# A change to a kernel

A Trainium2 kernel in Tile for eight cores. Each change is traced through the code before it is run; then its result is given, and at the end why.

## The inputs

From the reference program:

~~~python
kernel_name = 'mk_seq_postln_d1_jaxref_r8_02c4b4'
_drawn_inputs = setup_float32
def setup_float32(seed: int=0):
    np.random.seed(seed)
    _w = jnp.asarray
    def _L0_attn_setup():
        import jax, jax.numpy as jnp
        import numpy as np
        DIM = 128
        HEADS = 16
        DIM_HEAD = DIM // HEADS
        LATENT = DIM // 4
        SCALE = DIM_HEAD ** (-0.5)
        key = jax.random.key(0)
        ks = jax.random.split(key, 8)
        B, S = (2, 256)
        init = lambda k, shape, fan_in: jax.random.normal(k, shape, jnp.float32) * fan_in ** (-0.5)
        return {'x': jax.random.normal(ks[0], (B, S, DIM), jnp.float32), 'Wq': init(ks[1], (DIM, DIM), DIM), 'bq': jnp.zeros((DIM,), jnp.float32), 'Wl': init(ks[2], (DIM, LATENT), DIM), 'bl': jnp.zeros((LATENT,), jnp.float32), 'Wk': init(ks[3], (LATENT, DIM), LATENT), 'bk': jnp.zeros((DIM,), jnp.float32), 'Wv': init(ks[4], (LATENT, DIM), LATENT), 'bv': jnp.zeros((DIM,), jnp.float32), 'Wo': init(ks[5], (DIM, DIM), DIM), 'bo': jnp.zeros((DIM,), jnp.float32)}
    _L0_attn_in = _L0_attn_setup()
    def _L0_ffn_setup():
        import jax, jax.numpy as jnp
        import numpy as np
        B, L, H, E, FF, C = (4, 256, 128, 8, 512, 2)
        key = jax.random.key(0)
        ks = jax.random.split(key, 6)
        s = 0.02
        return {'x': jax.random.normal(ks[0], (B, L, H), dtype=jnp.float32), 'Wg': jax.random.normal(ks[1], (H, E), dtype=jnp.float32) * s, 'W1': jax.random.normal(ks[2], (E, H, FF), dtype=jnp.float32) * s, 'b1': jnp.zeros((E, FF), dtype=jnp.float32), 'W2': jax.random.normal(ks[3], (E, FF, H), dtype=jnp.float32) * s, 'b2': jnp.zeros((E, H), dtype=jnp.float32)}
    _L0_ffn_in = _L0_ffn_setup()
    _d = {'L0_attn_x': _L0_attn_in['x'], 'L0_attn_Wq': _L0_attn_in['Wq'], 'L0_attn_bq': _L0_attn_in['bq'], 'L0_attn_Wl': _L0_attn_in['Wl'], 'L0_attn_bl': _L0_attn_in['bl'], 'L0_attn_Wk': _L0_attn_in['Wk'], 'L0_attn_bk': _L0_attn_in['bk'], 'L0_attn_Wv': _L0_attn_in['Wv'], 'L0_attn_bv': _L0_attn_in['bv'], 'L0_attn_Wo': _L0_attn_in['Wo'], 'L0_attn_bo': _L0_attn_in['bo'], 'L0_ffn_Wg': _L0_ffn_in['Wg'], 'L0_ffn_W1': _L0_ffn_in['W1'], 'L0_ffn_b1': _L0_ffn_in['b1'], 'L0_ffn_W2': _L0_ffn_in['W2'], 'L0_ffn_b2': _L0_ffn_in['b2']}
    _x0 = _d['L0_attn_x']
    _d['L0_attn_x'] = jax.random.normal(jax.random.fold_in(jax.random.key(0), 1), (16, 256, 128), dtype=_x0.dtype)
    del _x0
    return _d
def setup_float32(seed=0):
    import zlib
    import numpy as np
    out = dict(_drawn_inputs(seed))
    spreads = {'L0_attn_bq': (0.0, 0.436),
     'L0_attn_bl': (0.0, 0.1),
     'L0_attn_bk': (0.0, 0.8),
     'L0_attn_bv': (0.0, 0.1),
     'L0_attn_bo': (0.0, 0.1),
     'L0_ffn_b1': (0.0, 0.427),
     'L0_ffn_b2': (0.0, 0.1)}
    factors = {}
    for name, (base, spread) in spreads.items():
        noise = np.random.default_rng([zlib.crc32(name.encode()), seed]).standard_normal(out[name].shape)
        drawn = base * np.exp(spread * noise) if base else spread * noise
        out[name] = jnp.asarray(drawn.astype(out[name].dtype))
    for name, factor in factors.items():
        out[name] = (out[name] * factor).astype(out[name].dtype)
    return out
def setup_inputs():
    return {k: jnp.asarray(v).astype(jnp.bfloat16) for k, v in setup_float32(0).items()}
~~~

## The kernel

This version passes the check below. Lines that stand in the diff are not repeated here, as marked.

~~~python
import numpy as np
import ml_dtypes
import concourse.bass as bass
from concourse import mybir
BF16 = mybir.dt.bfloat16
FP16 = mybir.dt.float16
F32 = mybir.dt.float32
ALU = mybir.AluOpType
ACTF = mybir.ActivationFunctionType
AX = mybir.AxisListType
ET = mybir.EngineType
DIM = 128
NH = 16
DH = 8
LAT = 32
E = 8
FF = 512
K_SEL = 1024
EPS = 1e-5
SCALE = DH ** -0.5
NCAND = 16
NITER = 6
GROUPS = [list(range(8))]
def input_shard_spec():
    return {"L0_attn_x": (("core_a", "core_b", "hbm"), None, None)}
def _consts():
    p = np.arange(128)
    ident = np.eye(128, dtype=np.float32)
    cbf = ident.astype(ml_dtypes.bfloat16)
    cols = []
# ... lines 31 to 40 stand in the diff
    return cbf, np.ascontiguousarray(cf), c16
def kernel(tc, ins, outs):
    nc = tc.nc
    out = outs[0]
    x_d = ins["L0_attn_x"]
    cbf_np, cf_np, c16_np = _consts()
    cbf_d = nc.inline_tensor(cbf_np, name="k_cbf")
    cf_d = nc.inline_tensor(cf_np, name="k_cf")
# ... lines 49 to 63 stand in the diff
            wl = wp.tile([128, LAT], BF16, name="wl")
            wq = wp.tile([128, 128], BF16, name="wq")
            wk = wp.tile([LAT + 1, 128], BF16, name="wk")
            wv = wp.tile([LAT + 1, 128], BF16, name="wv")
            bl = wp.tile([1, LAT], BF16, name="bl")
            bq = wp.tile([1, 128], BF16, name="bq")
            bo = wp.tile([1, 128], BF16, name="bo")
            wo = wp.tile([128, 128], BF16, name="wo")
            cf = wp.tile([128, NCF], F32, name="cf")
            m16 = wp.tile([128, NCAND], FP16, name="m16")
            wg = wp.tile([128, E], BF16, name="wg")
            wg0 = wp.tile([128, E], BF16, name="wg0")
# ... lines 76 to 86 stand in the diff
            nc.scalar.dma_start(out=cbf[:], in_=cbf_d[:, :])
            nc.sync.dma_start(out=wl[:], in_=ins["L0_attn_Wl"][:, :])
            nc.scalar.dma_start(out=wq[:], in_=ins["L0_attn_Wq"][:, :])
            nc.sync.dma_start(out=wk[0:LAT, :], in_=ins["L0_attn_Wk"][:, :])
            nc.sync.dma_start(out=cf[:], in_=cf_d[:, :])
            nc.scalar.dma_start(out=wv[0:LAT, :], in_=ins["L0_attn_Wv"][:, :])
            xload(nc.sync, 1)
            nc.gpsimd.dma_start(out=bl[:], in_=ins["L0_attn_bl"][:].unsqueeze(0))
            nc.gpsimd.dma_start(out=bq[:], in_=ins["L0_attn_bq"][:].unsqueeze(0))
# ... lines 96 to 165 stand in the diff
                v_ps = smp.tile([128, 2, 128], F32, name="v_ps", tag=tag)
                for i in range(2):
                    t = 2 * b + i
                    nc.tensor.matmul(v_ps[:, i, :], lhsT=latT[:, t * 128:(t + 1) * 128], rhs=wv[:],
                                     start=True, stop=True)
                nc.vector.tensor_copy(vaug[:, 2 * b:2 * b + 2, :, 0:DH],
                                      v_ps[:].rearrange("p t (h d) -> p t h d", h=NH))
            UNITS = [(b, jb, rp, vp) for b in range(2) for jb in range(2) for vp in range(2) for rp in range(2)]
# ... lines 174 to 187 stand in the diff
                nc.scalar.activation(pt[:], s_tiles.pop(g)[:], ACTF.Exp, scale=SCALE)
            def pvmul(g):
                b, jb, rp, vp = UNITS[g]
                blk = 2 * b + jb
                first = g % 8 == 0
                if first:
                    pvs[b] = smp.tile([128, 2, NH, DH + 1], F32, name="pv", tag="B" if b == 0 else "A")
                pv, pt = pvs[b], p_tiles.pop(g)
                for ri in range(2):
                    for vi in range(2):
                        h = 4 * (2 * rp + ri) + 2 * vp + vi
                        for ib in range(2):
                            nc.tensor.matmul(pv[:, ib, h, :], lhsT=pt[:, ri, vi, ib * 128:(ib + 1) * 128],
                                             rhs=vaug[:, blk, h, :], start=first, stop=(jb == 1),
                                             skip_group_check=True)
                            first = False
            ats, ys, mvs, rss = {}, {}, {}, {}
            def att_norm(b):
                pv = pvs.pop(b)
                rec = kp.tile([128, 2, NH], F32, name="rec")
                nc.vector.reciprocal(rec[:], pv[:, :, :, DH])
                at = kp.tile([128, 2, 128], BF16, name="at")
# ... lines 210 to 215 stand in the diff
                    nc.tensor.transpose(aT_ps[:, i, :], ats[b][:, i, :], ident)
# ... lines 217 to 230 stand in the diff
                for i in range(2):
                    nc.vector.bn_stats(st[:, i, :], src[:, i, :])
                for i in range(2):
                    nc.vector.bn_aggr(mv[:, i, :], st[:, i, :])
                ve = kp.tile([128, 2], F32, name="ve")
                nc.vector.tensor_scalar(ve[:], mv[:, :, 1], EPS, None, op0=ALU.add)
# ... lines 237 to 244 stand in the diff
                                            rss[b][:, i:i + 1], op0=ALU.subtract, op1=ALU.mult)
            def att_h(b):
                for i in range(2):
                    nc.vector.tensor_scalar(h_sb[:, 2 * b + i, :], ys[b][:, i, :], mvs[b][:, i, 0:1],
                                            rss[b][:, i:i + 1], op0=ALU.subtract, op1=ALU.mult)
            def ht_T(b, tag):
                hT_ps = smp.tile([128, 2, 128], BF16, name="hT_ps", tag=tag)
                for i in range(2):
                    nc.tensor.transpose(hT_ps[:, i, :], ht[:, 2 * b + i, :], ident)
                nc.vector.tensor_copy(hT[:, 2 * b:2 * b + 2, :], hT_ps[:])
            hTf = hT[:].rearrange("p t k -> p (t k)")
            def logits(b, tag):
                l_ps = smp.tile([128, 256], F32, name="l_ps", tag=tag)
                nc.tensor.matmul(l_ps[:], lhsT=wgr[:].rearrange("p e c -> p (e c)"), rhs=hTf[:, tok(b)],
                                 start=True, stop=True)
                nc.vector.tensor_copy(a2a_in[:, tok(b)], l_ps[:])
            lt = wp.tile([128, 4, E], F32, name="lt")
            def logits_T(b, tag):
                lt_ps = smp.tile([128, 2, E], F32, name="lt_ps", tag=tag)
                for i in range(2):
                    t = 2 * b + i
                    nc.tensor.matmul(lt_ps[:, i, :], lhsT=a2a_in[:, t * 128:(t + 1) * 128],
                                     rhs=identf.rearrange("p (e c) -> p e c", c=NCAND)[:, :, 0],
                                     start=True, stop=True)
                nc.vector.tensor_copy(lt[:, 2 * b:2 * b + 2, :], lt_ps[:])
            wgp = wp.tile([128, E], BF16, name="wgp")
            wgr = wp.tile([128, E, NCAND], BF16, name="wgr")
            w1p = wp.tile([128, E, FF], BF16, name="w1p")
# ... lines 273 to 280 stand in the diff
                nc.vector.tensor_mul(sq[:], wg[:], wg[:])
                nrm_ps = smp.tile([128, E], F32, name="nrm_ps", tag=tag)
                nc.tensor.matmul(nrm_ps[:], lhsT=onesb[:], rhs=sq[:], start=True, stop=True)
# ... lines 284 to 362 stand in the diff
                                 start=True, stop=True)
# ... lines 364 to 504 stand in the diff
~~~

## The check

Each version is built for the chip and then run in the instruction-level simulator with its race detector on. The run must end, and the outputs must be finite and agree with the reference within bounds. A version can fail by a data race, a semaphore race, a deadlock, NaN or inf, wrong values, a read of memory that it has not written, or a refusal by the build. The simulator fills memory that was never written with NaN and refuses most reads of bytes that still belong to an earlier tile. Tile gives a tile its slot at its first write; tiles of one tag take their slots in the order in which the code first writes them, while other ready work may be reordered; a deadlock over slots is found when the kernel is built.

## Change 1, to the kernel above

~~~diff
--- before.py
+++ after.py
@@ -31,10 +31,12 @@
     for v in range(4):
         cols.append(((p % 32) // 8 == v).astype(np.float32))
     c = p % NCAND
+    offs = [2.0 * (c + 1) / 17.0 ** (i + 1) for i in range(NITER)] + [np.zeros(128)]
+    cols.append(offs[0] - 1.0)
     for i in range(NITER):
-        cols.append(2.0 * (c + 1) / 17.0 ** (i + 1))
+        cols.append(offs[i + 1] - offs[i])
     for i in range(NITER):
-        cols.append(np.full(128, 2.0 / 17.0 ** (i + 1)))
+        cols += [np.full(128, 2.0 / 17.0 ** (i + 1))] * NCAND
     cf = np.stack(cols, axis=1).astype(np.float32)
     cf = np.concatenate([cf, ident], axis=1).astype(np.float32)
     c16 = (p[:, None] % NCAND == np.arange(NCAND)[None, :]).astype(np.float16)
@@ -49,15 +51,15 @@
     c16_d = nc.inline_tensor(c16_np, name="k_c16")
     NCF = cf_np.shape[1]
     with tc.sbuf_pool(name="w", bufs=1) as wp, tc.sbuf_pool(name="work", bufs=4) as kp, \
-            tc.psum_pool(name="big", bufs=3) as bigp, tc.psum_pool(name="small", bufs=1) as smp, \
-            tc.manual_schedule(engines={ET.PE, ET.Activation, ET.DVE, ET.Pool, ET.SP}):
+            tc.psum_pool(name="small", bufs=1) as smp, tc.manual_schedule(engines={ET.PE, ET.Activation, ET.DVE, ET.Pool, ET.SP}):
         a2a_in = wp.tile([128, 512], F32, name="a2a_in")
         a2a_out = wp.tile([128, 512], F32, name="a2a_out")
         tau_all = wp.tile([1, 8, 1], F32, name="tau_all")
-        o_mine = wp.tile([128, 4, 128], BF16, name="o_mine")
-        o_all = wp.tile([128, 8, 512], BF16, name="o_all")
-        with tc.collective(replica_groups=GROUPS, shared_outs=[a2a_out[:], tau_all[:], o_all[:]], sems=3) as cc:
-            s_a2a, s_tau, s_out = cc.sems
+        o_mine = [wp.tile([128, 2, 128], BF16, name=f"o_mine{b}") for b in range(2)]
+        o_all = [wp.tile([128, 8, 256], BF16, name=f"o_all{b}") for b in range(2)]
+        with tc.collective(replica_groups=GROUPS, shared_outs=[a2a_out[:], tau_all[:], o_all[0][:], o_all[1][:]],
+                           sems=4) as cc:
+            s_a2a, s_tau, *s_out = cc.sems
             x_sb = wp.tile([128, 4, 128], BF16, name="x_sb")
             cbf = wp.tile([128, 128], BF16, name="cbf")
             ident = cbf[:, 0:128]
@@ -76,11 +78,14 @@
             w1 = wp.tile([128, E, FF], BF16, name="w1")
             w10 = wp.tile([128, E, FF], BF16, name="w10")
             w2 = wp.tile([128, E, 4, 128], BF16, name="w2")
-            b2b = wp.tile([128, E, 128], BF16, name="b2b")
+            b2z = wp.tile([32, 4, 128], BF16, name="b2z")
             dum = wp.tile([1, 8], F32, name="dum")
-            ones_row = wp.tile([1, 256], BF16, name="ones_row")
+            onesb = wp.tile([128, 128], BF16, name="onesb")
+            ones256 = onesb[0:1, :].unsqueeze(1).broadcast_to([1, 2, 128])
+            km = wp.tile([128, 2, 4, 256], BF16, name="km")
+            nc.vector.memset(onesb[:], 1.0)
             nc.vector.memset(dum[:], 0.0)
-            nc.vector.memset(ones_row[:], 1.0)
+            nc.vector.memset(km[:, 0], 0.0)
             def xload(eng, b):
                 eng.dma_start(out=x_sb[:, 2 * b:2 * b + 2, :], in_=x_d[b].rearrange("(p i) d -> p i d", i=2))
             xload(nc.sync, 0)
@@ -96,70 +101,79 @@
             nc.gpsimd.dma_start(out=wk[LAT:LAT + 1, :], in_=ins["L0_attn_bk"][:].unsqueeze(0))
             nc.gpsimd.dma_start(out=wv[LAT:LAT + 1, :], in_=ins["L0_attn_bv"][:].unsqueeze(0))
             vmask = cf[:, 0:4]
-            offc = cf[:, 4:4 + NITER]
-            stepc = cf[:, 4 + NITER:4 + 2 * NITER]
-            identf = cf[:, 4 + 2 * NITER:4 + 2 * NITER + 128]
+            C0 = 4
+            C1 = C0 + 1 + NITER
+            C2 = C1 + NITER * NCAND
+            identf = cf[:, C2:C2 + 128]
             nc.scalar.activation(dum[:], dum[:], ACTF.Exp)
+            ones_f = wp.tile([1, 128], F32, name="ones_f")
+            mhalf = wp.tile([128, 4], F32, name="mhalf")
+            half = wp.tile([128, 1], F32, name="half")
+            latT = wp.tile([LAT + 1, 512], BF16, name="latT")
+            vaug = wp.tile([128, 4, NH, DH + 1], BF16, name="vaug")
+            ht = wp.tile([128, 4, 128], BF16, name="ht")
+            nc.vector.memset(latT[LAT:LAT + 1, :], 1.0)
+            nc.vector.memset(vaug[:, :, :, DH:DH + 1], 1.0)
+            nc.vector.memset(ht[:, :, 0:1], 1.0)
+            nc.gpsimd.memset(mhalf[:], -0.5)
+            nc.gpsimd.memset(half[:], 0.5)
+            nc.gpsimd.memset(km[:, 1], 0.0)
+            nc.gpsimd.memset(ones_f[:], 1.0)
+            nc.gpsimd.memset(b2z[:], 0.0)
+            nc.gpsimd.memset(w10[0:1, :, :], 0.0)
             nc.sync.dma_start(out=wo[:], in_=ins["L0_attn_Wo"][:, :])
             nc.sync.dma_start(out=bo[:], in_=ins["L0_attn_bo"][:].unsqueeze(0))
             nc.sync.dma_start(out=m16[:], in_=c16_d[:, :])
             nc.sync.dma_start(out=wg[:], in_=ins["L0_ffn_Wg"][:, :])
             nc.sync.dma_start(out=wg0[:], in_=ins["L0_ffn_Wg"][0:1, :].broadcast_to([128, E]))
             W1 = ins["L0_ffn_W1"]
+            nc.sync.dma_start(out=w1[0:1, :, :], in_=ins["L0_ffn_b1"][:, :].unsqueeze(0))
             for g in range(2):
                 es = slice(4 * g, 4 * g + 4)
-                nc.sync.dma_start(out=w1[:, es, :], in_=W1[es].rearrange("e h f -> h e f"))
-                nc.sync.dma_start(out=w10[:, es, :],
-                                  in_=W1[es, 0:1, :].rearrange("e h f -> h e f").broadcast_to([128, 4, FF]))
+                nc.sync.dma_start(out=w1[1:128, es, :], in_=W1[es, 1:128, :].rearrange("e h f -> h e f"))
+                nc.sync.dma_start(out=w10[1:128, es, :],
+                                  in_=W1[es, 0:1, :].rearrange("e h f -> h e f").broadcast_to([127, 4, FF]))
             for g in range(2):
                 es = slice(4 * g, 4 * g + 4)
                 nc.sync.dma_start(out=w2[:, es], in_=ins["L0_ffn_W2"][es].rearrange("e (c p) h -> p e c h", p=128))
-            nc.sync.dma_start(out=b2b[:], in_=ins["L0_ffn_b2"][:, :].unsqueeze(0).broadcast_to([128, E, 128]))
-            ones_f = wp.tile([1, 128], F32, name="ones_f")
-            mhalf = wp.tile([128, 4], F32, name="mhalf")
-            half = wp.tile([128, 1], F32, name="half")
-            onesb = wp.tile([128, 128], BF16, name="onesb")
-            latT = wp.tile([LAT + 1, 512], BF16, name="latT")
-            vaug = wp.tile([128, 4, NH, DH + 1], BF16, name="vaug")
-            ht = wp.tile([128, 4, 128], BF16, name="ht")
-            nc.vector.memset(latT[LAT:LAT + 1, :], 1.0)
-            nc.vector.memset(vaug[:], 1.0)
-            nc.vector.memset(ht[:, :, 0:1], 1.0)
-            nc.vector.memset(ones_f[:], 1.0)
-            nc.vector.memset(mhalf[:], -0.5)
-            nc.vector.memset(half[:], 0.5)
-            nc.vector.memset(onesb[:], 1.0)
+            for t in range(4):
+                nc.sync.dma_start(out=b2z[8 * t:8 * t + 8, t, :], in_=ins["L0_ffn_b2"][:, :])
             xT = wp.tile([128, 512], BF16, name="xT")
             qT = wp.tile([128, 512], BF16, name="qT")
-            kT = wp.tile([128, 512], BF16, name="kT")
             qm = wp.tile([128, 2, 4, 256], BF16, name="qm")
             h_sb = wp.tile([128, 4, 128], BF16, name="h_sb")
             hT = wp.tile([128, 4, 128], BF16, name="hT")
             def tok(b):
                 return slice(b * 256, (b + 1) * 256)
+            def warm(n, tag):
+                w_ps = smp.tile([128, 128], F32, name="w_ps", tag=tag)
+                for _ in range(n):
+                    nc.tensor.matmul(w_ps[:], lhsT=onesb[:], rhs=onesb[:], start=True, stop=True)
             def proj_x(b, tag):
                 t_ps = smp.tile([128, 256], BF16, name="t_ps", tag=tag)
                 for i in range(2):
                     nc.tensor.transpose(t_ps[:, i * 128:(i + 1) * 128], x_sb[:, 2 * b + i, :], ident)
                 nc.vector.tensor_copy(xT[:, tok(b)], t_ps[:])
-            def proj_lat(b, tag, eng):
+            def proj_lat(b, tag):
                 lat_ps = smp.tile([LAT, 256], F32, name="lat_ps", tag=tag)
                 nc.tensor.matmul(lat_ps[:], lhsT=wl[:], rhs=xT[:, tok(b)], start=True, stop=False)
-                nc.tensor.matmul(lat_ps[:], lhsT=bl[:], rhs=ones_row[:], start=False, stop=True)
-                if eng is nc.scalar:
-                    nc.scalar.copy(latT[0:LAT, tok(b)], lat_ps[:])
-                else:
-                    nc.vector.tensor_copy(latT[0:LAT, tok(b)], lat_ps[:])
+                nc.tensor.matmul(lat_ps[:], lhsT=bl[:], rhs=ones256, start=False, stop=True)
+                nc.vector.tensor_copy(latT[0:LAT, tok(b)], lat_ps[:])
             def proj_q(b, dst, eng):
                 nc.tensor.matmul(dst, lhsT=wq[:], rhs=xT[:, tok(b)], start=True, stop=False)
-                nc.tensor.matmul(dst, lhsT=bq[:], rhs=ones_row[:], start=False, stop=True)
+                nc.tensor.matmul(dst, lhsT=bq[:], rhs=ones256, start=False, stop=True)
                 if eng is nc.scalar:
                     nc.scalar.copy(qT[:, tok(b)], dst)
                 else:
                     nc.vector.tensor_copy(qT[:, tok(b)], dst)
             def proj_k(b, dst):
                 nc.tensor.matmul(dst, lhsT=wk[:], rhs=latT[:, tok(b)], start=True, stop=True)
-                nc.vector.tensor_copy(kT[:, tok(b)], dst)
+            def rows_k(b, src, r, eng):
+                rows = slice(32 * r, 32 * r + 32)
+                if eng is nc.scalar:
+                    nc.scalar.copy(km[rows, b, r, :], src[rows, :])
+                else:
+                    nc.vector.tensor_copy(km[rows, b, r, :], src[rows, :])
             def mask_q(b, v):
                 nc.vector.tensor_scalar(qm[:, b, v, :], qT[:, tok(b)], vmask[:, v:v + 1], None, op0=ALU.mult)
             def proj_v(b, tag):
@@ -174,14 +188,11 @@
             s_tiles, p_tiles, pvs = {}, {}, {}
             def scores(g):
                 b, jb, rp, vp = UNITS[g]
-                blk = 2 * b + jb
                 s_ps = bigp.tile([128, 2, 2, 256], F32, name="s_ps", tag="bg")
                 s_tiles[g] = s_ps
                 for ri in range(2):
-                    r = 2 * rp + ri
-                    rows = slice(32 * r, 32 * r + 32)
-                    nc.tensor.matmul(s_ps[:, ri], lhsT=kT[rows, blk * 128:(blk + 1) * 128],
-                                     rhs=qm[rows, b, 2 * vp:2 * vp + 2, :], start=True, stop=True)
+                    nc.tensor.matmul(s_ps[:, ri], lhsT=km[:, b, 2 * rp + ri, jb * 128:(jb + 1) * 128],
+                                     rhs=qm[:, b, 2 * vp:2 * vp + 2, :], start=True, stop=True)
             def expo(g):
                 pt = kp.tile([128, 2, 2, 256], BF16, name="pt")
                 p_tiles[g] = pt
@@ -210,6 +221,14 @@
                 nc.vector.tensor_tensor(at[:].rearrange("p i (h d) -> p i h d", h=NH), pv[:, :, :, 0:DH],
                                         rec[:].unsqueeze(3).broadcast_to([128, 2, NH, DH]), op=ALU.mult)
                 ats[b] = at
+            def att_res(b, tag):
+                y_ps = smp.tile([128, 2, 128], F32, name="y_ps", tag=tag)
+                ys[b] = y_ps
+                for i in range(2):
+                    nc.tensor.matmul(y_ps[:, i, :], lhsT=ident, rhs=x_sb[:, 2 * b + i, :], start=(i == 0), stop=False,
+                                     skip_group_check=True)
+                    nc.tensor.matmul(y_ps[:, i, :], lhsT=onesb[0:1, :], rhs=bo[:], start=False, stop=False,
+                                     skip_group_check=True)
             def att_T(b, tag):
                 aT_ps = smp.tile([128, 2, 128], BF16, name="aT_ps", tag=tag)
                 for i in range(2):
@@ -217,14 +236,11 @@
                 aT = kp.tile([128, 2, 128], BF16, name="aT")
                 nc.vector.tensor_copy(aT[:], aT_ps[:])
                 ats[b] = aT
-            def att_out(b, tag):
-                y_ps = smp.tile([128, 2, 128], F32, name="y_ps", tag=tag)
-                ys[b] = y_ps
+            def att_out(b):
                 aT = ats.pop(b)
                 for i in range(2):
-                    nc.tensor.matmul(y_ps[:, i, :], lhsT=ident, rhs=x_sb[:, 2 * b + i, :], start=True, stop=False)
-                    nc.tensor.matmul(y_ps[:, i, :], lhsT=ones_row[:, 0:128], rhs=bo[:], start=False, stop=False)
-                    nc.tensor.matmul(y_ps[:, i, :], lhsT=aT[:, i, :], rhs=wo[:], start=False, stop=True)
+                    nc.tensor.matmul(ys[b][:, i, :], lhsT=aT[:, i, :], rhs=wo[:], start=False, stop=True,
+                                     skip_group_check=True)
             def ln_stats(src, key):
                 st = kp.tile([128, 2, 6], F32, name="st")
                 mv = kp.tile([128, 2, 2], F32, name="mv")
@@ -237,8 +253,6 @@
                 rs = kp.tile([128, 2], F32, name="rs")
                 nc.gpsimd.tensor_tensor(rs[:], ve[:], mhalf[:, 0:2], op=ALU.pow)
                 mvs[key], rss[key] = mv, rs
-            def att_ln(b):
-                ln_stats(ys[b], b)
             def att_ht(b):
                 for i in range(2):
                     nc.vector.tensor_scalar(ht[:, 2 * b + i, 1:128], ys[b][:, i, 1:128], mvs[b][:, i, 0:1],
@@ -273,8 +287,8 @@
             sq = wp.tile([128, E], BF16, name="sq")
             bnd2 = wp.tile([128, 1], F32, name="bnd2")
             bnd = wp.tile([128, 1], F32, name="bnd")
-            off = wp.tile([128, NITER], F32, name="off")
-            step = wp.tile([128, NITER], F32, name="step")
+            off = wp.tile([128, 1 + NITER], F32, name="off")
+            stp = wp.tile([128, NITER, NCAND + 1], F32, name="stp")
             def prep_gate(tag):
                 nc.vector.tensor_sub(wgp[:], wg[:], wg0[:])
                 nc.vector.tensor_copy(wgr[:], wgp[:].unsqueeze(2).broadcast_to([128, E, NCAND]))
@@ -284,79 +298,80 @@
                 nc.vector.tensor_reduce(bnd2[:], nrm_ps[:], axis=AX.X, op=ALU.max)
                 nc.vector.tensor_scalar(bnd2[:], bnd2[:], 128.0 * 1.05, 1e-12, op0=ALU.mult, op1=ALU.add)
                 nc.gpsimd.tensor_tensor(bnd[:], bnd2[:], half[:], op=ALU.pow)
-                nc.vector.tensor_scalar(off[:], offc, bnd[:], None, op0=ALU.mult)
-                nc.vector.tensor_scalar(step[:], stepc, bnd[:], None, op0=ALU.mult)
+            def prep_steps():
+                nc.vector.tensor_scalar(off[:], cf[:, C0:C1], bnd[:], None, op0=ALU.mult)
+                nc.vector.tensor_scalar(stp[:, :, 0:NCAND], cf[:, C1:C2].rearrange("p (i c) -> p i c", c=NCAND),
+                                        bnd[:], None, op0=ALU.mult)
             def prep_w1(e):
                 nc.vector.tensor_sub(w1p[:, e, :], w1[:, e, :], w10[:, e, :])
             FU = [(b, e) for b in range(2) for e in range(E)]
-            u_tiles, h_tiles = {}, {}
+            u_tiles, h_tiles, y2s = {}, {}, {}
             ysb = wp.tile([128, E, 4, 128], BF16, name="ysb")
-            def ffn1(f):
+            def ffn1(f, half_):
                 b, e = FU[f]
-                u_ps = bigp.tile([128, 4, 256], F32, name="u_ps", tag="bg")
-                u_tiles[f] = u_ps
-                for c in range(4):
-                    nc.tensor.matmul(u_ps[:, c, :], lhsT=w1p[:, e, c * 128:(c + 1) * 128], rhs=hTf[:, tok(b)],
+                if half_ == 0:
+                    u_tiles[f] = fp.tile([128, 4, 256], F32, name="u_ps", tag="u")
+                for c in (2 * half_, 2 * half_ + 1):
+                    nc.tensor.matmul(u_tiles[f][:, c, :], lhsT=w1p[:, e, c * 128:(c + 1) * 128], rhs=hTf[:, tok(b)],
                                      start=True, stop=True)
             def gelu(f):
                 hid = kp.tile([128, 4, 256], BF16, name="hid")
                 h_tiles[f] = hid
                 nc.scalar.activation(hid[:], u_tiles.pop(f)[:], ACTF.Gelu)
-            y2s = {}
-            def ffn2(f, tag):
+            def ffn2(f, i):
                 b, e = FU[f]
-                hid = h_tiles.pop(f)
-                y2 = smp.tile([128, 2, 128], F32, name="y2", tag=tag)
-                y2s[f] = y2
-                for i in range(2):
-                    for c in range(4):
-                        nc.tensor.matmul(y2[:, i, :], lhsT=hid[:, c, i * 128:(i + 1) * 128], rhs=w2[:, e, c, :],
-                                         start=(c == 0), stop=(c == 3))
+                if i == 0:
+                    y2s[f] = fp.tile([128, 2, 128], F32, name="y2", tag="y2")
+                hid = h_tiles[f]
+                for c in range(4):
+                    nc.tensor.matmul(y2s[f][:, i, :], lhsT=hid[:, c, i * 128:(i + 1) * 128], rhs=w2[:, e, c, :],
+                                     start=(c == 0), stop=(c == 3))
             def ffn_ev(f):
                 b, e = FU[f]
-                nc.vector.tensor_tensor(ysb[:, e, 2 * b:2 * b + 2, :], y2s.pop(f)[:],
-                                        b2b[:, e, :].unsqueeze(1).broadcast_to([128, 2, 128]), op=ALU.add)
+                y2 = y2s.pop(f)
+                if f in GATED:
+                    for i in range(2):
+                        nc.vector.tensor_scalar(ysb[:, e, 2 * b + i, :], y2[:, i, :], gb[:, 2 * b + i, e:e + 1], None,
+                                                op0=ALU.mult)
+                elif f % 4 == 3:
+                    nc.scalar.copy(ysb[:, e, 2 * b:2 * b + 2, :], y2[:])
+                else:
+                    nc.vector.tensor_copy(ysb[:, e, 2 * b:2 * b + 2, :], y2[:])
             cmp = wp.tile([128, 512], FP16, name="cmp")
             srch = {}
             def search_init():
-                lo = kp.tile([128, 1], F32, name="lo")
-                nc.vector.tensor_scalar(lo[:], bnd[:], -1.0, None, op0=ALU.mult)
-                cand = kp.tile([128, 1], F32, name="cand")
-                nc.vector.tensor_add(cand[:], lo[:], off[:, 0:1])
-                srch["lo"], srch["cand"] = lo, cand
+                n_ps = smp.tile([128, NCAND + 1], F32, name="n_ps", tag="B")
+                nc.vector.memset(n_ps[:, NCAND:NCAND + 1], 1e9)
+                srch["n"] = n_ps
+                srch["cand"] = off[:, 0:1]
             def search_count(it):
                 cnt = kp.tile([128, 1], FP16, name="cnt")
                 with nc.allow_low_precision(reason="counts up to 512 are exact in fp16"):
-                    nc.vector.tensor_scalar(cmp[:], a2a_out[:], srch["cand"][:], 0.0, op0=ALU.is_ge, op1=ALU.add,
+                    nc.vector.tensor_scalar(cmp[:], a2a_out[:], srch["cand"], 0.0, op0=ALU.is_ge, op1=ALU.add,
                                             accum_out=cnt[:])
-                n_ps = smp.tile([128, NCAND], F32, name="n_ps", tag="A")
-                nc.tensor.matmul(n_ps[:], lhsT=cnt[:].broadcast_to([128, 128]), rhs=m16[:], start=True, stop=True)
-                srch["n"] = n_ps
-                if it + 1 < NITER:
-                    base = kp.tile([128, 1], F32, name="base")
-                    nc.vector.tensor_add(base[:], srch["lo"][:], off[:, it + 1:it + 2])
-                    srch["base"] = base
+                srch["cnt"] = cnt
+                nc.vector.tensor_add(stp[:, it, NCAND:NCAND + 1], srch["cand"], off[:, it + 1:it + 2])
+            def search_sum(it):
+                nc.tensor.matmul(srch["n"][:, 0:NCAND], lhsT=srch["cnt"][:].broadcast_to([128, 128]), rhs=m16[:],
+                                 start=True, stop=True)
             def search_update(it):
-                ge = kp.tile([128, NCAND], F32, name="ge")
-                nn = kp.tile([128, 1], F32, name="nn")
-                nc.vector.tensor_scalar(ge[:], srch["n"][:], float(K_SEL) - 0.5, 0.0, op0=ALU.is_ge, op1=ALU.add,
-                                        accum_out=nn[:])
-                if it + 1 < NITER:
-                    cand = kp.tile([128, 1], F32, name="cand")
-                    nc.vector.scalar_tensor_tensor(cand[:], nn[:], step[:, it:it + 1], srch["base"][:],
-                                                   op0=ALU.mult, op1=ALU.add)
-                    srch["cand"] = cand
-                nlo = kp.tile([128, 1], F32, name="lo")
-                nc.vector.scalar_tensor_tensor(nlo[:], nn[:], step[:, it:it + 1], srch["lo"][:],
-                                               op0=ALU.mult, op1=ALU.add)
-                srch["lo"] = nlo
+                ge = kp.tile([128, NCAND + 1], F32, name="ge")
+                cand = kp.tile([128, 1], F32, name="cand")
+                nc.vector.scalar_tensor_tensor(ge[:], srch["n"][:], float(K_SEL) - 0.5, stp[:, it, :],
+                                               op0=ALU.is_ge, op1=ALU.mult, accum_out=cand[:])
+                srch["cand"] = cand[:]
             def search_send():
-                inc = cc.remote_dma_broadcast_einops(tau_all[:], srch["lo"][0:1, :], remote_sem=s_tau,
+                inc = cc.remote_dma_broadcast_einops(tau_all[:], srch["cand"][0:1, :], remote_sem=s_tau,
                                                      repeat="R p f -> S p R f")
                 cc.wait_inc(s_tau, inc, acquire=[tau_all[:]])
             sg = wp.tile([128, 4, E], F32, name="sg")
             gb = wp.tile([128, 4, E], F32, name="gb")
+            gbh = wp.tile([128, 4, E], BF16, name="gbh")
+            gT = wp.tile([32, 128], BF16, name="gT")
             zs = {}
+            def gate_sig():
+                nc.scalar.activation(sg[:], lt[:], ACTF.Tanh, scale=0.5)
+                nc.vector.tensor_scalar(sg[:], sg[:], 0.5, 0.5, op0=ALU.mult, op1=ALU.add)
             def gates():
                 tb_ps = smp.tile([128, E], F32, name="tb_ps", tag="A")
                 nc.tensor.matmul(tb_ps[:], lhsT=ones_f[:], rhs=tau_all[:].rearrange("p r f -> p (r f)"),
@@ -364,141 +379,192 @@
                 gm = wp.tile([128, 4, E], F32, name="gm")
                 nc.vector.tensor_tensor(gm[:], lt[:], tb_ps[:].unsqueeze(1).broadcast_to([128, 4, E]), op=ALU.is_ge)
                 nc.vector.tensor_tensor(gb[:], gm[:], sg[:], op=ALU.mult)
-            def gate_sig():
-                nc.scalar.activation(sg[:], lt[:], ACTF.Tanh, scale=0.5)
-                nc.vector.tensor_scalar(sg[:], sg[:], 0.5, 0.5, op0=ALU.mult, op1=ALU.add)
+                nc.vector.tensor_copy(gbh[:], gb[:])
+            def gates_T():
+                gT_ps = smp.tile([32, 128], BF16, name="gT_ps", tag="A")
+                nc.tensor.transpose(gT_ps[:], gbh[:].rearrange("p t e -> p (t e)"), ident)
+                nc.vector.tensor_copy(gT[:], gT_ps[:])
             dgs = {}
-            def diag(b, eng):
-                for i in range(2):
-                    t = 2 * b + i
-                    dg = kp.tile([128, E, 128], BF16, name="dg")
-                    dgs[t] = dg
-                    for e in range(E):
-                        if e < 6:
-                            nc.vector.tensor_scalar(dg[:, e, :], ident, gb[:, t, e:e + 1], None, op0=ALU.mult)
-                        else:
-                            nc.scalar.activation(dg[:, e, :], ident, ACTF.Copy, scale=gb[:, t, e:e + 1])
-            def combine(b, tag):
+            def diag(t, e, eng):
+                dg = dgp.tile([128, 128], BF16, name="dg", tag=f"dg{t}_{e}")
+                dgs[t, e] = dg
+                if eng == "v":
+                    nc.vector.tensor_scalar(dg[:], ident, gb[:, t, e:e + 1], None, op0=ALU.mult)
+                elif eng == "p":
+                    nc.gpsimd.tensor_scalar(dg[:], ident, gb[:, t, e:e + 1], 1.0, op0=ALU.mult, op1=ALU.mult)
+                else:
+                    nc.scalar.activation(dg[:], ident, ACTF.Copy, scale=gb[:, t, e:e + 1])
+            def comb_start(b, tag):
                 z_ps = smp.tile([128, 2, 128], F32, name="z_ps", tag=tag)
                 zs[b] = z_ps
                 for i in range(2):
                     t = 2 * b + i
-                    nc.tensor.matmul(z_ps[:, i, :], lhsT=ident, rhs=h_sb[:, t, :], start=True, stop=False)
-                    for e in range(E):
-                        nc.tensor.matmul(z_ps[:, i, :], lhsT=dgs[t][:, e, :], rhs=ysb[:, e, t, :], start=False,
-                                         stop=(e == E - 1))
+                    nc.tensor.matmul(z_ps[:, i, :], lhsT=ident, rhs=h_sb[:, t, :], start=(i == 0), stop=False,
+                                     skip_group_check=True)
+                    nc.tensor.matmul(z_ps[:, i, :], lhsT=gT[:], rhs=b2z[:, t, :], start=False, stop=False,
+                                     skip_group_check=True)
+            def comb(b, i, e, last):
+                t = 2 * b + i
+                lhsT = ident if 8 * b + e in GATED else dgs[t, e][:]
+                nc.tensor.matmul(zs[b][:, i, :], lhsT=lhsT, rhs=ysb[:, e, t, :], start=False, stop=last,
+                                 skip_group_check=True)
             def final(b):
                 z = zs[b]
                 ln_stats(z, 2 + b)
                 for i in range(2):
-                    nc.vector.tensor_scalar(o_mine[:, 2 * b + i, :], z[:, i, :], mvs[2 + b][:, i, 0:1],
+                    nc.vector.tensor_scalar(o_mine[b][:, i, :], z[:, i, :], mvs[2 + b][:, i, 0:1],
                                             rss[2 + b][:, i:i + 1], op0=ALU.subtract, op1=ALU.mult)
-            proj_x(0, "A")
-            qk0 = bigp.tile([128, 2, 512], F32, name="qk0", tag="bg")
-            proj_lat(0, "B", nc.vector)
-            proj_q(0, qk0[:, 0, 0:256], nc.scalar)
-            proj_k(0, qk0[:, 1, 0:256])
-            mask_q(0, 0)
-            mask_q(0, 1)
-            scores(0)
-            scores(1)
-            mask_q(0, 2)
-            mask_q(0, 3)
-            proj_v(0, "A")
-            def prep1(g):
-                if g == 0:
-                    proj_x(1, "A")
-                elif g == 1:
-                    proj_lat(1, "A", nc.vector)
-                elif g == 2:
-                    qk1 = smp.tile([128, 2, 256], F32, name="qk1", tag="A")
-                    proj_q(1, qk1[:, 0, :], nc.vector)
-                    proj_k(1, qk1[:, 1, :])
-                elif g == 3:
-                    for v in range(4):
-                        mask_q(1, v)
-                    proj_v(1, "A")
-                elif g == 4:
-                    prep_gate("A")
-                elif g == 8:
-                    att_norm(0)
-                    for e in range(2):
-                        prep_w1(e)
-                elif g == 9:
-                    att_T(0, "B")
-                elif g == 10:
-                    att_out(0, "B")
-                    att_ln(0)
-                    prep_w1(2)
-                    prep_w1(3)
-                    att_ht(0)
-                    att_h(0)
-                elif g == 13:
-                    ht_T(0, "B")
-                elif g == 14:
-                    logits(0, "B")
-                    for e in range(4, E):
-                        prep_w1(e)
-                elif g == 15:
-                    logits_T(0, "B")
-            for g in range(16):
-                expo(g)
-                if g + 2 < 16:
-                    scores(g + 2)
-                if g < 15:
+                inc = cc.remote_dma_broadcast_einops(o_all[b][:], o_mine[b][:].rearrange("p t h -> p (t h)"),
+                                                     remote_sem=s_out[b], repeat="R p f -> S p R f")
+                cc.wait_inc(s_out[b], inc, acquire=[o_all[b][:]])
+            with tc.psum_pool(name="big", bufs=3) as bigp:
+                warm(18, "B")
+                proj_x(0, "A")
+                q0 = bigp.tile([128, 256], F32, name="q0", tag="bg")
+                k0 = bigp.tile([128, 256], F32, name="k0", tag="bg")
+                warm(4, "B")
+                proj_lat(0, "A")
+                proj_q(0, q0[:], nc.scalar)
+                warm(3, "B")
+                proj_k(0, k0[:])
+                mask_q(0, 0)
+                mask_q(0, 1)
+                rows_k(0, k0, 0, nc.vector)
+                rows_k(0, k0, 1, nc.scalar)
+                warm(4, "B")
+                scores(0)
+                rows_k(0, k0, 2, nc.vector)
+                rows_k(0, k0, 3, nc.vector)
+                proj_v(0, "A")
+                scores(1)
+                mask_q(0, 2)
+                mask_q(0, 3)
+                def side(g):
+                    if g == 0:
+                        proj_x(1, "A")
+                    elif g == 1:
+                        proj_lat(1, "A")
+                    elif g == 2:
+                        q1 = smp.tile([128, 256], F32, name="q1", tag="A")
+                        proj_q(1, q1[:], nc.vector)
+                        for v in range(4):
+                            mask_q(1, v)
+                    elif g == 3:
+                        k1 = smp.tile([128, 256], F32, name="k1", tag="A")
+                        proj_k(1, k1[:])
+                        for r in range(4):
+                            rows_k(1, k1, r, nc.vector)
+                    elif g == 4:
+                        proj_v(1, "A")
+                    elif g == 5:
+                        prep_gate("A")
+                    elif g == 6:
+                        prep_steps()
+                        for e in range(2):
+                            prep_w1(e)
+                    elif g == 7:
+                        att_res(0, "A")
+                        att_norm(0)
+                    elif g == 8:
+                        att_T(0, "B")
+                        prep_w1(2)
+                    elif g == 9:
+                        att_out(0)
+                        ln_stats(ys[0], 0)
+                        prep_w1(3)
+                        att_ht(0)
+                        att_h(0)
+                        for e in range(4, 6):
+                            prep_w1(e)
+                    elif g == 12:
+                        ht_T(0, "B")
+                    elif g == 13:
+                        logits(0, "B")
+                        for e in range(6, 8):
+                            prep_w1(e)
+                    elif g == 14:
+                        logits_T(0, "B")
+                for g in range(16):
+                    expo(g)
+                    if g + 2 < 16:
+                        scores(g + 2)
                     pvmul(g)
-                prep1(g)
-                if g == 3:
-                    pass
-            nc.gpsimd.dma_start(out=w1p[0:1, :, :], in_=ins["L0_ffn_b1"][:, :].unsqueeze(0))
-            ffn1(0)
-            pvmul(15)
-            att_norm(1)
-            nc.scalar.activation(dum[:], dum[:], ACTF.Gelu)
-            ffn1(1)
-            att_T(1, "A")
-            def tail1(f):
-                if f == 0:
-                    att_out(1, "A")
-                    att_ln(1)
-                    att_ht(1)
-                elif f == 2:
-                    ht_T(1, "B")
-                    logits(1, "B")
-                    att_h(1)
+                    side(g)
+            with tc.psum_pool(name="ffn", bufs=2, reuse_waits="tile") as fp, tc.sbuf_pool(name="dgp", bufs=1) as dgp:
+                nc.scalar.activation(dum[:], dum[:], ACTF.Gelu)
+                GATED = {14, 15}
+                ev = []
+                def at(t, fn, *a):
+                    ev.append((t, len(ev), fn, a))
+                T0, TF = 2.2, 1.06
+                at(0, att_res, 1, "B")
+                at(0, att_norm, 1)
+                at(0.1, ffn1, 0, 0)
+                at(0.35, ffn1, 0, 1)
+                at(0.6, ffn1, 1, 0)
+                at(0.85, ffn1, 1, 1)
+                at(1.0, att_T, 1, "A")
+                at(1.6, att_out, 1)
+                at(2.0, ln_stats, ys, 1)
+                at(3.4, att_ht, 1)
+                at(4.1, ht_T, 1, "A")
+                at(4.6, att_h, 1)
+                at(4.55, logits, 1, "A")
+                def send_logits():
                     inc = cc.remote_dma_broadcast_einops(a2a_out[:], a2a_in[:], remote_sem=s_a2a,
                                                          rearrange="R (S c) f -> S (R c) f")
                     cc.wait_inc(s_a2a, inc, acquire=[a2a_out[:]])
-                elif f == 3:
-                    logits_T(1, "A")
-                    search_init()
-                elif f == 4:
-                    gate_sig()
-            for f in range(16):
-                gelu(f)
-                if f + 2 < 16:
-                    ffn1(f + 2)
-                tail1(f)
-                if 5 <= f < 5 + NITER:
-                    search_count(f - 5)
-                ffn2(f, "B")
-                ffn_ev(f)
-                if 5 <= f < 5 + NITER:
-                    search_update(f - 5)
-                if f == 4 + NITER:
-                    search_send()
-                if f == 14:
-                    gates()
-                    diag(0, None)
-                    combine(0, "A")
-            final(0)
-            diag(1, None)
-            combine(1, "B")
-            final(1)
-            inc = cc.remote_dma_broadcast_einops(o_all[:], o_mine[:].rearrange("p t h -> p (t h)"), remote_sem=s_out,
-                                                 repeat="R p f -> S p R f")
-            cc.wait_inc(s_out, inc, acquire=[o_all[:]])
-        ov = out[:, :, :].rearrange("(r b) (p i) d -> p r b (i d)", r=8, b=2, i=2)
-        oa = o_all[:].rearrange("p r (b f) -> p r b f", b=2)
-        for r in range(4):
-            (nc.sync if r % 2 == 0 else nc.scalar).dma_start(out=ov[:, 2 * r:2 * r + 2], in_=oa[:, 2 * r:2 * r + 2])
+                at(5.2, send_logits)
+                at(5.5, logits_T, 1, "A")
+                at(5.3, search_init)
+                at(7.5, gate_sig)
+                TS, TI = 6.8, 1.5
+                for it in range(NITER):
+                    at(TS + TI * it, search_count, it)
+                    at(TS + TI * it + .72, search_sum, it)
+                    at(TS + TI * it + 1.15, search_update, it)
+                TE = TS + TI * NITER
+                at(TE, search_send)
+                TG = TE + 1.4
+                at(TG, gates)
+                at(TG + .5, gates_T)
+                for f in range(16):
+                    base = T0 + TF * f
+                    at(base - 1.0, gelu, f)
+                    if f + 2 < 16:
+                        at(base, ffn1, f + 2, 0)
+                        at(base + .26, ffn1, f + 2, 1)
+                    at(base + .53, ffn2, f, 0)
+                    at(base + .79, ffn2, f, 1)
+                    at(base + 1.25, ffn_ev, f)
+                def diags(b, n):
+                    k = 0
+                    for e in range(E):
+                        if 8 * b + e in GATED:
+                            continue
+                        for i in range(2):
+                            diag(2 * b + i, e, "vvpv"[k % 4] if b == 0 else "vvav"[k % 4])
+                            k += 1
+                def combine(b):
+                    for e in range(E):
+                        for i in range(2):
+                            comb(b, i, e, e == E - 1)
+                at(TG + .6, diags, 0, 0)
+                at(TG + 1.0, comb_start, 0, "A")
+                at(TG + 1.5, combine, 0)
+                TZ = T0 + TF * 16 + .5
+                at(max(TG + 2.6, TZ - 1.5), diags, 1, 0)
+                at(max(TG + 3, TZ), final, 0)
+                at(max(TG + 3.1, TZ), comb_start, 1, "B")
+                at(max(TG + 3.5, TZ + .1), combine, 1)
+                at(max(TG + 4.5, TZ + 1), final, 1)
+                ev.sort(key=lambda q: (q[0], q[1]))
+                for _, _, fn, a in ev:
+                    if fn is ln_stats:
+                        a = (a[0][a[1]], a[1])
+                    fn(*a)
+        ov = out[:, :, :].rearrange("(r b) (p i) d -> b p r (i d)", r=8, b=2, i=2)
+        for b in range(2):
+            for r in range(2):
+                (nc.sync if r % 2 == 0 else nc.scalar).dma_start(out=ov[b][:, 4 * r:4 * r + 4],
+                                                                 in_=o_all[b][:, 4 * r:4 * r + 4])
~~~

### Trace

**Step 1. Hunks in order.**
- `_consts`: 1+6 offset-difference columns, then 6×16 step columns, then ident.
- Pools: `big` is no longer opened at the top; `o_mine` and `o_all` are split by b; four semaphores replace three.
- `b2b` becomes `b2z` [32,4,128]; `ones_row` becomes `onesb` and the view `ones256`; `km` replaces `kT`, with memsets on DVE and Pool.
- Row 0 of `w1` takes b1, and row 0 of `w10` is zeroed.
- `warm`, `rows_k` and `scores` (K=128 contraction) are new or altered.
- `att_res` is split out of `att_out`; `y_ps` is now first written in `att_res`.
- `off`/`stp` and the search are rewritten; `n_ps` gets 17 columns and lives in tag "B".
- ffn1/ffn2 go in halves in a new PSUM pool `ffn`; `GATED`, `gates_T`, per-expert `diag` and `comb` are new.
- The body becomes `side(g)` in a 16-trip loop, then a sorted event list; the output goes out in two halves.

**Step 2. Constant columns.** `C0 = 4`, `C1 = 4+1+6 = 11`, `C2 = 11+96 = 107`, and identf is `cf[:, 107:235]`. The columns are appended as 4 vmask, 1, 6, 96, which matches.

**Step 3. Search arithmetic.** `off[:,0]` is (offs0−1)·bnd, that is lo plus the first offset. At trip it, `stp[:, it, 16]` = cand + (offs[it+1]−offs[it])·bnd, that is lo + offs[it+1]·bnd. The update multiplies (n ≥ 1023.5) by step for 16 columns, and column 16 holds 1e9, so its product is the base. If `accum_out` sums, cand = base + nn·step; at it=5 offs[6] is zero, so cand is the new lo. The accumulator's reduction for this instruction is not shown. The `start=True` matmul over columns 0–15 clears written bits, not data (the Trainium skill, PSUM page), so 1e9 in column 16 survives.

**Step 4. PSUM totals.** `small` has tags A and B, one bank each. `big` has three slots of 4 KiB, 6 banks. Total 8. Later, `ffn` has u 2×2 banks and y2 2×1 bank, 6 again. It fits.

**Step 5. km and scores.** Are the rows outside block r zero? `nc.vector.memset(km[:, 0], 0.0)` and `nc.gpsimd.memset(km[:, 1], 0.0)` write them, and `rows_k` fills only rows 32r to 32r+31 of plane r. `scores(0)` reads planes 0,1 and masks 0,1; `scores(1)` (rp=1, vp=0) reads planes 2,3; all are written above their reads. `scores(8)` is issued in trip g=6, after side(2) and side(3) wrote the b=1 halves. The product equals the former 32-row one.

**Step 6. Slots of "bg".** q0, k0, s0 take the three slots; s1 follows q0, whose reader is the ACT copy to qT; s2 follows k0, whose last reader is `rows_k(0, k0, 3, ...)`. No reader stands behind its waiter.

**Step 7. Tags A and B through the attention loop.** Tag B: the warm tiles have no readers and end; then pv for b=0 from `pvmul(0)`. Tag A by trip: t_ps at g=0, lat_ps at 1, q1 at 2, k1 at 3, v_ps at 4, nrm_ps at 5, nothing at 6. Each is evacuated by DVE in its own trip. At g=7:
`att_res(0, "A")`
`att_norm(0)`
`att_res` allocates `y_ps` in tag A, sets `ys[0] = y_ps` and writes it on PE with two matmuls per half, `stop=False`.

**Step 8. Trip g=8.** Who takes tag A next? The loop body is `expo(g)`, `scores(g + 2)`, `pvmul(g)`, `side(g)`. With g=8, UNITS[8] has b=1, `first = g % 8 == 0` is true, and the unchanged line runs:
`pvs[b] = smp.tile([128, 2, NH, DH + 1], F32, name="pv", tag="B" if b == 0 else "A")`
So pv for b=1 also wants tag A, and `smp` has `bufs=1`. The first matmul of `pvmul(8)` needs `y_ps` of b=0 released.

**Step 9. When is `y_ps` of b=0 released?** Its remaining accessors are `att_out(0)` on PE (`nc.tensor.matmul(ys[b][:, i, :], lhsT=aT[:, i, :], ...)`), then `ln_stats(ys[0], 0)`, `att_ht(0)` and `att_h(0)` on DVE. All are called at `g == 9`. `att_out` reads aT, which comes from `att_T(0, "B")`, called in side(8). Both `att_T` and `att_out` are PE work written after `pvmul(8)`.

**Step 10. Could PE run them first?** Data alone would allow it: `att_T(0)` needs only `att_norm(0)` and tag B, which att_norm frees. But the kernel opens `tc.manual_schedule(engines={ET.PE, ET.Activation, ET.DVE, ET.Pool, ET.SP})`, which names PE, and the event list sorted by hand shows that written order is meant as issue order. By the Trainium skill's TensorE page, matmuls stay in program order on the chip, only weight loads being pulled ahead. With PE in written order, `pvmul(8)` waits for the release of `y_ps`; the release waits for `att_out(0)`; `att_out(0)` stands behind `pvmul(8)`. That is a cycle.

**Step 11. Was the cycle absent before?** Formerly `att_out(0, "B")` at g=10 both allocated and finished `y_ps` in tag B, after aT_ps of the same tag was evacuated. Tag A belonged to pv of b=1 throughout. Moving the residual matmuls to trip 7 in tag A is what makes the lifetime cross `pvmul(8)`. Tag B would not have been free at that point either, since pv of b=0 is read by `att_norm(0)` below.

**Step 12. The second half, for comparison.** `att_res(1, "B")` runs with pv(1) in A: lt_ps of b=0 in B is already copied out, `att_norm(1)` reads A, `att_T(1,"A")` follows. `n_ps` in B (5.3) follows `att_h` (4.6). z_ps of b=1 in B comes after the search. No cycle there.

**Step 13. Gating.** TE = 6.8+9 = 15.8 and TG = 17.2; `ffn_ev(14)` stands at 2.2+14.84+1.25 = 18.29, after `gates`, so gb is written. `gT` rows 8t+e meet the matching nonzero rows of `b2z[:, t, :]`. Row 0 of w1p is b1−0, and ht column 0 is 1, which gives the bias. These values are consistent.

**Step 14. Weighing.** The arithmetic rewrites trace correctly. The residue of doubt is whether the matmul builder takes the [1,2,128] `ones256` against a 256-column output, and the unseen accumulator rule. The slot cycle over tag A in trip 8 holds on every schedule that keeps PE in written order, and a slot deadlock is found at build time, before any value is computed. The forecast is a deadlock.

Verdict before the run: it deadlocks (chance of passing: 8 in 100).

### Result

The version deadlocked.

~~~text
concourse.bass_interp.DeadlockException: Deadlock detected!
Tile pv_428 (needed by I-429, InstMatmult from kernel.py::211) is waiting for a slot of tag 'A' of pool 'small' (bufs=1); all of that tag's slots are held by y_ps_414.
If the tiles on a line above must be live at the same time, raise bufs= for their tag or give some of them another tag.
Core 0, ins I-430, InstMatmult from kernel.py::211 deadlocked waiting for instruction I-429, InstMatmult from kernel.py::211 to start in instruction I-430
Core 0, ins I-431, InstMatmult from kernel.py::211 deadlocked waiting for instruction I-429, InstMatmult from kernel.py::211 to start in instruction I-431
Core 0, ins I-433, InstMatmult from kernel.py::211 deadlocked waiting for instruction I-430, InstMatmult from kernels/tile_own_e
~~~

## Trying a fix

Steps 8 to 10 found it: pv_428, first written by I-429 in pvmul(8), waits for tag 'A' held by y_ps_414 from att_res(0, "A"). The repair allocates y_ps in tag "B" in trip 9, after aT_ps is copied out, since all eight banks are taken.

~~~diff
--- before.py
+++ after.py
@@ -464,5 +464,4 @@
                             prep_w1(e)
                     elif g == 7:
-                        att_res(0, "A")
                         att_norm(0)
                     elif g == 8:
@@ -470,4 +469,5 @@
                         prep_w1(2)
                     elif g == 9:
+                        att_res(0, "B")
                         att_out(0)
                         ln_stats(ys[0], 0)
~~~

Tag "A" then passes from nrm_ps to pv of b=1. Tag "B" goes from pv of b=0 to aT_ps, y_ps and hT_ps, each with its readers written before the next owner, so no cycle remains and PSUM stays at eight banks. Still untested are the later event list, the sum in accum_out of scalar_tensor_tensor, and the 1e9 column beside the matmul. The deadlock may have hidden a fault there. Chance of passing: 72 in 100.

The patched version passed the check.

The pass confirms that moving `att_res(0, ...)` to trip 9 in tag "B" cures the fault for the check; no order beyond that is added, and the version was not run on a chip. It gives up the early start of the residual matmuls for b=0, which now follow `att_T(0, "B")`. For b=1 `att_res(1, "B")` still runs ahead. No other printed place needed mending for the check.

## Why change 1 failed

A slot of a tag with `bufs=1` is held until its tile's last access, and `tc.manual_schedule` keeps PE in written order, so nothing that last access depends on, in queue order or for data, may wait for the next owner's first write. Here the last access is `att_h(0)` on DVE; it needs `att_out(0)` on PE, which stands behind `pvmul(8)`. The rule comes from the message together with the schedule. Before change 1, `att_out(0, "B")` both allocated `y_ps` and finished its matmuls in trip 10, while pv of b=1 held the other tag.

On a chip. The build stops while the instructions are being ordered, so no program exists and nothing reaches a chip.

The trace in hindsight. The forecast of a deadlock was right for the right cause; steps 8 to 10 decided it, and they hold. Step 12 also holds: `y_ps` of b=1 ends with `att_h` at 4.6, before `n_ps` takes tag B at 5.3.

Step 10 took written order on PE from the name of `tc.manual_schedule`; the message bears that out. The doubt of step 14 about the accumulator's reduction is untouched by the failure. The patched version keeps it and `ones256` and passes, which settles both for the simulator.

To carry over. When the first write of a PSUM tile is moved earlier under a hand-ordered schedule, list every first write of the same tag between the new place and the tile's last reader; with `bufs=1`, one such write on the engine that must still finish the tile closes a cycle.
